# A change to a kernel

A Trainium2 kernel in raw Bass. Each change is traced through the code before it is run; then its result is given, and at the end why.

## The inputs

From the reference program:

~~~python
kernel_name = 'mk_prb_d2_jaxref_r8_c2f5c0'
~~~

The reference program's inputs, by name, type and shape:

~~~text
L0_attn_x: float32 [4, 512, 256]
L0_attn_wq: float32 [256, 256]
L0_attn_bq: float32 [256]
L0_attn_wk: float32 [256, 256]
L0_attn_bk: float32 [256]
L0_attn_wv: float32 [256, 256]
L0_attn_bv: float32 [256]
L0_attn_wo: float32 [256, 256]
L0_attn_bo: float32 [256]
L0_ffn_router_weight: float32 [32, 256]
L0_ffn_e_bias: float32 [32]
L0_ffn_Wg: float32 [32, 176, 256]
L0_ffn_Wu: float32 [32, 176, 256]
L0_ffn_Wd: float32 [32, 256, 176]
L0_ffn_sWg: float32 [352, 256]
L0_ffn_sWu: float32 [352, 256]
L0_ffn_sWd: float32 [256, 352]
L1_attn_Wq: float32 [16, 256]
L1_attn_Wk: float32 [16, 256]
L1_attn_Wog: float32 [256, 256]
L1_attn_Wig: float32 [256, 256]
L1_attn_g_weight: float32 [256]
L1_ffn_gate_weight: float32 [8, 256]
L1_ffn_gate_w: float32 [8, 176, 256]
L1_ffn_up_w: float32 [8, 176, 256]
L1_ffn_down_w: float32 [8, 256, 176]
L1_ffn_sh_gate_w: float32 [352, 256]
L1_ffn_sh_up_w: float32 [352, 256]
L1_ffn_sh_down_w: float32 [256, 352]
~~~

## The kernel

This version passes the check below. Parts that the changes do not touch are left out, as marked.

~~~python
from contextlib import ExitStack
import numpy as np
import concourse.bass as bass
from concourse import mybir
F32 = mybir.dt.float32
F32R = mybir.dt.float32r
I32 = mybir.dt.int32
U32 = mybir.dt.uint32
ALU = mybir.AluOpType
ACT = mybir.ActivationFunctionType
AX_X = mybir.AxisListType.X
P = 128
D = 256
KD = D // P
BATCH, SEQ = 4, 512
T = BATCH * SEQ
BLK = 512
NBLK = T // BLK
NT = T // P
HT = NT // 2
HEAD = 16
NH = P // HEAD
LN_EPS = 1e-5
TINY = 1e-8
E0, G0, F0 = 32, 8, 176
TOPG0, TOPK0, SCALE0 = 4, 8, 2.5
E1, G1, F1 = 8, 4, 176
TOPG1, TOPK1 = 2, 2
SHARED = 2 * F0
SC = 3
FH = F0 // 2
PAIRS = HT * P * TOPK0
NB = PAIRS // P + E0 - 1
SLOTS = NB * P
ALL_BLOCKS = 2 * NB
XB_RING, WD_RING, YB_RING, YK_RING = 4, 3, 3, 6
# ... lines 37 to 42 stand in the diff
TILES1 = -(-(E1 * F1 + SHARED) // P)
KC1 = 2 * E1 + 1
UNITS1 = 4 * TILES1
CH = 32
NCH = SEQ // CH
GLA_SCALE = float(HEAD) ** -0.5
QUARTERS = 4
C_ID, C_HEADS, C_CAUSAL, C_NEGL, C_START = 0, P, 2 * P, 3 * P, 4 * P
C_TRI = C_START + SEQ
C_EPS = C_TRI + G1 * G1
C_HSEL = C_EPS + 1
C_THR = C_HSEL + NH
C_PIDX = C_THR + HT
C_ALL = C_PIDX + 1
V_BQ, V_GW, V_ROUTE0 = 0, 2, 4
V_ROUTE1 = V_ROUTE0 + KD * E0
V_ALL = V_ROUTE1 + KD * E1
R_BKV, R_BO, R_EB = 0, 2 * D, 3 * D
R_ALL = R_EB + E0
KVW = P + 2
SW = P + NH
STD_AT, WIDTH_AT, LOGITS_AT, ROUTE_AT = 0, 2, 6, 7
COMB_AT = ROUTE_AT + 6
KQ_AT = 9
DECAY_AT = 12
CHUNKS_AT = 18
MEAN_AT = CHUNKS_AT + NCH
OUT_AT = MEAN_AT + NBLK
LAST_STEP = OUT_AT + 3 * NBLK
COMBINE0_AT = NB + 8
PREP0_AT = COMBINE0_AT + SCATTERS
COMBINE1 = 5
PREP1_AT = -(-SCATTERS // COMBINE1)
SPLIT1_AT = NB + 72
SLOT_SUMS_AT = (2, 9)
EXPERT_ROW_AT = (12, 14)
def needed(n):
    return n > 0
def build(nc, x_nat, w_attn, sh_gu, sh_dn, wgu0, wdn0, vecs, rows, consts, w_gla, moe1, expand1, out_t):
    with ExitStack() as ctx:
        def sem(name):
            return ctx.enter_context(nc.semaphore(name))
        def f(ap):
            return ap.bitcast(F32)
        banks = ctx.enter_context(nc.psum_tensor("banks", [P, 8, BLK], F32))
        bank = [banks[:, i, :] for i in range(8)]
        def region(start, limit):
            cursor = [start]
            def at(name, shape, dt=F32):
                size = 4
                for n in shape[1:]:
                    size *= n
                t = nc.alloc_sbuf_tensor_at(name, shape, dt, offset=cursor[0])
                cursor[0] += -(-size // 32) * 32
                assert cursor[0] <= limit, (name, cursor[0], limit)
                return t
            return at
        BASE, END = 4224, 229368 // 32 * 32
        XN_AT = BASE
        ACC_AT = XN_AT + 16384
        TOK_AT = ACC_AT + 16384
        W_AT = TOK_AT + 16384
        HI_AT = W_AT + E0 * EXPERT_BYTES
        SP_AT = HI_AT + 2 * 16384
        WD_AT = SP_AT + 14080
        YK_AT = WD_AT + WD_RING * 2 * D * 4
        SMALL_AT = YK_AT + YK_RING * D * 4
        main = region(XN_AT, SP_AT)
        xn = main("xn", [P, KD, T])
        acc = main("acc", [P, NT, D])
        tok = main("tok", [P, NT, D])
        wgu = main("wgu", [P, E0, KD, 2 * F0])
        xn_hi = main("xn_hi", [P, KD, T], F32R)
        xn_lo = main("xn_lo", [P, KD, T], F32R)
        small = region(SMALL_AT, END)
        cst = small("cst", [P, C_ALL])
        vec = small("vec", [P, V_ALL])
        row = small("row", [P, R_ALL])
        mean_w = small("mean_w", [P, P])
        ones = small("ones", [P, P])
# ... lines 123 to 125 left out
        slot_idx = small("slot_idx", [P, NT, TOPK0], U32)
        wk = small("wk", [P, NT, TOPK0])
# ... lines 128 to 143 left out
        yb = own("yb", [P, YB_RING, D])
# ... lines 145 to 147 left out
        w0 = early("w0", [P, KD, 4 * D])
        shw = early("shw", [P, KD, 2 * SHARED])
        shd = early("shd", [P, SC, D])
        kv = early("kv", [P, 2, 4, 4, KVW])
        kvx = early("kvx", [P, 4, D])
        qf = early("qf", [P, 2, 2, BLK])
        qx = early("qx", [P, 2, BLK])
        state = early("state", [P, 2, SW])
        inv = early("inv", [P, 2, NH])
        a_nat = early("a_nat", [P, 4, D])
        at_ = early("a_turned", [P, KD, BLK])
        wk_eq = early("wk_eq", [P, HT, TOPK0, E0])
        score = early("score", [P, NT, E0])
        pick = early("pick", [P, NT, E0])
        rep = early("rep", [P, NT, E0])
        group = early("group", [P, NT, G0])
        rank = early("rank", [P, NT, G0])
        top = early("top", [P, NT, 8])
        tot = early("tot", [P, NT, 1])
        mask = early("mask", [P, 2, E0, HT])
        upto = early("upto", [P, E0, HT])
        slot = early("slot", [P, 2, HT, E0])
        n_blocks = early("n_blocks", [P, 2, E0])
        ends = early("ends", [P, 2, E0])
        bases = early("bases", [P, 2, E0])
        is_end = early("is_end", [P, 2, E0])
        e_col = early("e_col", [P, 2, 1])
        top_slot = early("top_slot", [P, NT, TOPK0])
        beside = region(SP_AT, WD_AT)
        sh_s = beside("sh_s", [P, 2, SHARED])
        sh_h = beside("sh_h", [P, 2, SHARED])
        sh_t = beside("sh_t", [P, 2, SC, P])
        pairs_ = beside("pairs_", [P, 2, 2, HT, G0, 2])
        over = beside("over", [P, E0, HT])
        reset = beside("reset", [P, E0, HT])
        zeros = region(YK_AT, SMALL_AT)("zeros", [P, FILL_ROWS * D])
        late = region(W_AT, HI_AT)
        w_raw = late("w_raw", [P, 2, 3 * D])
        e_raw = late("e_raw", [P, 2, P])
        e_sel = late("e_sel", [P, 2, P], F32R)
        w_gu_hi = late("w_gu_hi", [P, 2, 2 * D], F32R)
        w_gu_lo = late("w_gu_lo", [P, 2, 2 * D], F32R)
        w_dn_hi = late("w_dn_hi", [P, 2, D], F32R)
        w_dn_lo = late("w_dn_lo", [P, 2, D], F32R)
        gate = late("gate", [P, 2, BLK])
        h_hi = late("h_hi", [P, 2, BLK], F32R)
        h_lo = late("h_lo", [P, 2, BLK], F32R)
        kq_at = W_AT + 32768
        kq = region(kq_at, HI_AT)
        kq_hi = kq("kq_hi", [P, KD, 2, BATCH, P], F32R)
        kq_lo = kq("kq_lo", [P, KD, 2, BATCH, P], F32R)
        gla = region(kq_at, HI_AT)
        q_bd = gla("q_bd", [P, NCH, BATCH, CH])
        k_bd = gla("k_bd", [P, NCH, BATCH, CH])
        e_bd = gla("e_bd", [P, NCH, BATCH, CH])
        og_hi = gla("og_hi", [P, KD, 2 * D], F32R)
        og_lo = gla("og_lo", [P, KD, 2 * D], F32R)
        rec_q = gla("rec_q", [P, SEQ])
        rec_k = gla("rec_k", [P, SEQ])
        run = gla("run", [P, SEQ])
        x_chunk = gla("x_chunk", [P, 2, KD, BATCH, CH])
        sc = gla("sc", [P, 2, P])
        ke = gla("ke", [P, 2, P])
        v_nat = gla("v_nat", [P, 2, D])
        s_st = gla("s_st", [P, 2, D])
        a_hi = gla("a_hi", [P, KD, 2, BLK], F32R)
        free_sp = region(SP_AT, WD_AT)
        a_lo = free_sp("a_lo", [P, KD, 2, BLK], F32R)
        std = free_sp("std", [P, 2, BLK])
        w1_raw = region(WD_AT, YK_AT)("w1_raw", [P, KD, 2 * HEAD + 2 * D])
        og_gate = w1_raw[:].rearrange("p k n -> p (k n)")[:, 0:KD * BLK].rearrange("p (k n) -> p k n", k=KD)
        turned = region(TOK_AT, W_AT)("turned", [P, QUARTERS, 2, D])
        free_tok = region(TOK_AT, W_AT)
        square = free_tok("square", [P, 2, KD, BLK])
        comb_t = free_tok("comb_t", [KC1, T], F32R)
        xg = [nc.dram_tensor(f"xg{h}", (SLOTS, D), F32).ap() for h in range(2)]
        yg = [nc.dram_tensor(f"yg{h}", (SLOTS, D), F32).ap() for h in range(2)]
        x_in = [sem(f"x_in{c}") for c in range(NBLK)]
        const_in = sem("const_in")
        rows_in = sem("rows_in")
        shared_in = sem("shared_in")
        w0_in = sem("w0_in")
        w_in = [sem(f"w_in{c}") for c in range(len(W_CHUNKS))]
        fill_in = [sem(f"fill_in{h}") for h in range(2)]
        scat_in = [sem(f"scat_in{h}") for h in range(2)]
        xb_in = [sem(f"xb_in{s}") for s in range(XB_RING)]
        wd_in = [sem(f"wd_in{s}") for s in range(WD_RING)]
        y_st = [sem(f"y_st{s}") for s in range(YB_RING)]
        yk_in = [sem(f"yk_in{s}") for s in range(YK_RING)]
        gla_in = sem("gla_in")
        raw_in = [sem(f"raw_in{b}") for b in range(2)]
        stored = sem("stored")
        const_made = sem("const_made")
        zeros_made = sem("zeros_made")
        bo_added = sem("bo_added")
        var_done = sem("var_done")
        std_done = sem("std_done")
        nat_normed = sem("nat_normed")
        width_tp = sem("width_tp")
        normed = sem("normed")
        logits_done = sem("logits_done")
        score_done = sem("score_done")
        upto_done = sem("upto_done")
        slot_mm = sem("slot_mm")
        slots_done = sem("slots_done")
        expert_done = sem("expert_done")
        table_mm = sem("table_mm")
        table_done = sem("table_done")
        wk_done = sem("wk_done")
        sh_gate_mm = sem("sh_gate_mm")
        sh_up_mm = sem("sh_up_mm")
        sh_silu = sem("sh_silu")
        sh_hid = sem("sh_hid")
        sh_tp = sem("sh_tp")
        sh_turned = sem("sh_turned")
        sh_dn_mm = sem("sh_dn_mm")
        sh_added = sem("sh_added")
        kv_mm = sem("kv_mm")
        kv_biased = sem("kv_biased")
        kv_min = sem("kv_min")
        kv_exped = sem("kv_exped")
        kv_full = sem("kv_full")
        q_mm = sem("q_mm")
        q_biased = sem("q_biased")
        q_min = sem("q_min")
        q_exped = sem("q_exped")
        q_full = sem("q_full")
        state_mm = sem("state_mm")
        state_masked = sem("state_masked")
        ratio_mm = sem("ratio_mm")
        attn_nat = sem("attn_nat")
        attn_tp = sem("attn_tp")
        attn_turned = sem("attn_turned")
        projected = sem("projected")
        attn_added = sem("attn_added")
        x_tp = sem("x_tp")
        xt_done = sem("xt_done")
        gu_mm = sem("gu_mm")
        sg_done = sem("sg_done")
        hid_done = sem("hid_done")
        ht_tp = sem("ht_tp")
        ht_done = sem("ht_done")
        d_mm = sem("d_mm")
        y_done = sem("y_done")
        combined = sem("combined")
        var1_done = sem("var1_done")
        std1_done = sem("std1_done")
        nat1_normed = sem("nat1_normed")
        width1_tp = sem("width1_tp")
        normed1 = sem("normed1")
        acc_tp = sem("acc_tp")
        acc_turned = sem("acc_turned")
        norm_hi = sem("norm_hi")
        norm_lo = sem("norm_lo")
        logits1_done = sem("logits1_done")
        score1_done = sem("score1_done")
        softmax_exp = sem("softmax_exp")
        comb_done = sem("comb_done")
        comb_tp = sem("comb_tp")
        comb_t_done = sem("comb_t_done")
        gu_hi_done = sem("gu_hi_done")
        gu_lo_done = sem("gu_lo_done")
        dn_hi_done = sem("dn_hi_done")
        dn_lo_done = sem("dn_lo_done")
        cw_mm = sem("cw_mm")
        gate_mm = sem("gate_mm")
        up_mm = sem("up_mm")
        down_mm = sem("down_mm")
        silu_done = sem("silu_done")
        weighted = sem("weighted")
        hid1_done = sem("hid1_done")
        h_hi_done = sem("h_hi_done")
        h_lo_done = sem("h_lo_done")
        acc_read = sem("acc_read")
        gla_split = sem("gla_split")
        gla_kq_mm = sem("gla_kq_mm")
        gla_act = sem("gla_act")
        gla_ready = sem("gla_ready")
        decays_done = sem("decays_done")
        bd_clear = sem("bd_clear")
        rms_used = sem("rms_used")
        chunk_in = sem("chunk_in")
        v_tp = sem("v_tp")
        v_done = sem("v_done")
        sc_mm = sem("sc_mm")
        sc_done = sem("sc_done")
        upd_mm = sem("upd_mm")
        s_done = sem("s_done")
        o_mm = sem("o_mm")
        o_done = sem("o_done")
        o_hi_done = sem("o_hi_done")
        o_lo_done = sem("o_lo_done")
        osq_done = sem("osq_done")
        ms_mm = sem("ms_mm")
        rms_std = sem("rms_std")
        diag_done = sem("diag_done")
        spread_mm = sem("spread_mm")
        y_added = sem("y_added")
        go_mm = sem("go_mm")
        go_silu = sem("go_silu")
        y1_done = sem("y1_done")
        chain = sem("chain")
        pool_chain = sem("pool_chain")
        state_clear = sem("state_clear")
        block = ctx.enter_context(nc.Block())
        def blk(c):
            return slice(c * BLK, (c + 1) * BLK)
        def stores_before(n, s):
            return len(range(s, n, YB_RING))
        def whole(ap):
            return ap.rearrange("p a n -> p (a n)")
        @block.sync
        def _(sp):
            def tokens_in(c):
                sp.dma_start(acc[:, 4 * c:4 * c + 4, :], x_nat[blk(c), :].rearrange("(j p) d -> p j d", p=P))\
                    .then_inc(x_in[c], 16)
# ... lines 364 to 369 stand in the diff
                sp.dma_start(wgu[:, first:last], wgu0[:, first:last]).then_inc(w_in[c], 16)
            tokens_in(0)
            sp.dma_start(cst[:], consts).then_inc(const_in, 16)
            tokens_in(1)
            sp.dma_start(vec[:], vecs).then_inc(rows_in, 16)
            sp.dma_start(row[:], rows.partition_broadcast(P)).then_inc(rows_in, 16)
            sp.dma_start(shw[:], sh_gu).then_inc(shared_in, 16)
            tokens_in(2)
            tokens_in(3)
            sp.dma_start(shd[:], sh_dn).then_inc(shared_in, 16)
            sp.wait_ge(zeros_made, 1)
            fill(0)
            sp.dma_start(w0[:], w_attn).then_inc(w0_in, 16)
            experts_in(0)
            fill(1)
# ... lines 385 to 392 stand in the diff
                    sp.wait_ge(scat_in[h], 16 * SCATTERS)
                if needed(g - XB_RING + 1):
                    sp.wait_ge(x_tp, g - XB_RING + 1)
                sp.dma_start(xb[:, g % XB_RING, :], xg[h][b * P:(b + 1) * P, :]).then_inc(xb_in[g % XB_RING], 16)
            def down_weights(g):
                h, b = divmod(g, NB)
                e = sp.value_load(table[0:1, h, b:b + 1], min_val=0, max_val=E0 - 1)
                if needed(g - WD_RING + 1):
                    sp.wait_ge(d_mm, g - WD_RING + 1)
                sp.dma_start(wd[:, g % WD_RING].rearrange("p a n -> p (a n)"),
                             wdn0[bass.ds(e, 1), :, :].rearrange("a p n -> p (a n)"))\
                    .then_inc(wd_in[g % WD_RING], 16)
            def block_out(g):
                h, b = divmod(g, NB)
                sp.wait_ge(y_done, g + 1)
                sp.dma_start(yg[h][b * P:(b + 1) * P, :], yb[:, g % YB_RING, :]).then_inc(y_st[g % YB_RING], 16)
            def load_tile(n, m):
                sp.dma_start(w_raw[:, n % 2, :], moe1[m]).then_inc(raw_in[n % 2], 16)
                sp.dma_start(e_raw[0:KC1, n % 2, :], expand1[m]).then_inc(raw_in[n % 2], 16)
            for g in range(4):
# ... lines 413 to 418 stand in the diff
                if g + 2 < ALL_BLOCKS:
# ... lines 420 to 425 stand in the diff
                    load_tile(1, 1)
            block_out(ALL_BLOCKS - 1)
            sp.wait_ge(d_mm, ALL_BLOCKS)
            sp.dma_start(w1_raw[:], w_gla).then_inc(gla_in, 16)
            for n in range(2, 2 * TILES1):
                sp.wait_ge(dn_lo_done, n - 1)
                sp.wait_ge(gu_lo_done, n - 1)
                load_tile(n, n % TILES1)
            for c in range(NBLK):
                sp.wait_ge(y_added, c + 1)
                sp.dma_start(out_t[:, 4 * c:4 * c + 4].rearrange("p t k n -> p (t k n)"),
                             acc[:, 4 * c:4 * c + 4, :].rearrange("p t n -> p (t n)")).then_inc(stored, 16)
            sp.wait_ge(stored, 16 * NBLK)
        @block.gpsimd
        def _(pool):
            v = nc.gpsimd
            v.memset(zeros[:], 0.0).then_inc(zeros_made, 1)
            v.memset(mean_w[:], 1.0 / D)
            v.memset(ones[:], 1.0)
            v.memset(over[:], 1.0)
            v.memset(reset[:], 1.0).then_inc(pool_chain, 1)
            pool.wait_ge(pool_chain, 1)
            v.memset(reset[:, :, 0:1], 0.0).then_inc(const_made, 1)
            v.memset(kv[:, :, :, :, P:KVW], 1.0).then_inc(const_made, 1)
            pool.wait_ge(rows_in, 32)
            for c in range(NBLK):
                pool.wait_ge(nat_normed, c + 1)
                x = acc[:, 4 * c:4 * c + 4, :]
                v.tensor_tensor(x, x, row[:, R_BO:R_BO + D].unsqueeze(1).to_broadcast([P, 4, D]), ALU.add)\
                    .then_inc(bo_added, 1)
            for h in range(2):
                pool.wait_ge(slots_done, h + 1)
# ... lines 458 to 463 stand in the diff
                for s in range(YB_RING):
                    pool.wait_ge(y_st[s], 16 * stores_before(NB * (h + 1), s))
                for i in range(SCATTERS):
                    n = SCATTERS * h + i
                    t, k = HT * h + i // TOPK0, i % TOPK0
                    if n >= YK_RING:
                        pool.wait_ge(combined, n - YK_RING + 1)
                    pool.indirect_dma_start(yk[:, n % YK_RING, :], None, yg[h],
                                            bass.IndirectOffsetOnAxis(ap=slot_idx[:, t, k:k + 1], axis=0))\
                        .then_inc(yk_in[n % YK_RING], 16)
            def norm_parts(h):
                for q in range(QUARTERS):
                    n = QUARTERS * h + q + 1
                    cols = slice((8 * h + 2 * q) * P, (8 * h + 2 * q + 2) * P)
                    pool.wait_ge(normed1, n)
                    v.tensor_copy(xn_hi[:, :, cols], xn[:, :, cols]).then_inc(norm_hi, 1)
                    pool.wait_ge(norm_hi, n)
                    v.tensor_tensor(xn_lo[:, :, cols], xn[:, :, cols], f(xn_hi[:, :, cols]),
                                    ALU.subtract).then_inc(norm_lo, 1)
            outputs_in(0)
            norm_parts(0)
            outputs_in(1)
            pool.wait_ge(gu_mm, ALL_BLOCKS)
            v.memset(f(kq_hi[:]), 0.0)
            v.memset(f(kq_lo[:]), 0.0)
            v.memset(e_bd[:], 0.0).then_inc(pool_chain, 1)
            pool.wait_ge(gla_in, 16)
            v.tensor_copy(og_hi[:], w1_raw[:, :, 2 * HEAD:]).then_inc(pool_chain, 1)
            pool.wait_ge(pool_chain, 3)
            raw = w1_raw[:, :, 0:2 * HEAD].rearrange("p k (w h) -> p k w h", w=2)
            for b in range(BATCH):
                part = (slice(None), slice(None), slice(None), b, slice(32 * b, 32 * b + HEAD))
                v.tensor_copy(kq_hi[part], raw).then_inc(pool_chain, 1)
            v.tensor_tensor(og_lo[:], w1_raw[:, :, 2 * HEAD:], f(og_hi[:]), ALU.subtract).then_inc(gla_split, 1)
            pool.wait_ge(pool_chain, 3 + BATCH)
            for b in range(BATCH):
                part = (slice(None), slice(None), slice(None), b, slice(32 * b, 32 * b + HEAD))
                v.tensor_tensor(kq_lo[part], raw, f(kq_hi[part]), ALU.subtract).then_inc(gla_split, 1)
            norm_parts(1)
            pool.wait_ge(gla_kq_mm, 2)
            v.memset(q_bd[:], 0.0)
            v.memset(k_bd[:], 0.0).then_inc(bd_clear, 1)
            def chunk_values(i):
                if i >= 2:
                    pool.wait_ge(v_tp, i - 1)
                v.tensor_copy(x_chunk[:, i % 2], xn[:].rearrange("p k (b c s) -> p c k b s", b=BATCH, s=CH)[:, i])\
                    .then_inc(chunk_in, 1)
            chunk_values(0)
            chunk_values(1)
            v.memset(s_st[:, 0, :], 0.0).then_inc(state_clear, 1)
            for i in range(2, NCH):
                chunk_values(i)
            for c in range(NBLK + 1):
                if c < NBLK:
                    pool.wait_ge(o_hi_done, c + 1)
                    if c >= 2:
                        pool.wait_ge(go_mm, 2 * (c - 1))
                    v.tensor_tensor(a_lo[:, :, c % 2, :], xn[:, :, blk(c)], f(a_hi[:, :, c % 2, :]),
                                    ALU.subtract).then_inc(o_lo_done, 1)
                if c >= 1:
                    b = c - 1
                    pool.wait_ge(y1_done, c)
                    pool.wait_ge(acc_read, 4 if b < 2 else 8)
                    x = acc[:, 4 * b:4 * b + 4, :].rearrange("p t (k n) -> p k t n", k=KD)
                    v.tensor_tensor(x, x, xn[:, :, blk(b)].rearrange("p k (t n) -> p k t n", n=P),
                                    ALU.add).then_inc(y_added, 1)
        @block.tensor
        def _(pe):
            eye = cst[:, C_ID:C_ID + P]
            everything = slice(None)
            def to_width(c, k):
                pe.wait_ge(nat_normed, c + 1)
                if c >= 1:
                    pe.wait_ge(normed, 2 * c + k - 1)
                for j in range(4):
                    mm = pe.transpose(bank[6 + k][:, j * P:(j + 1) * P],
                                      tok[:, 4 * c + j, k * P:(k + 1) * P], eye)
                mm.then_inc(width_tp, 1)
            def logits0(h):
                pe.wait_ge(rows_in, 32)
                pe.wait_ge(normed, 4 * h + 4)
                for t in range(HT):
                    for k in range(KD):
                        mm = pe.matmul(bank[7][:, t * E0:(t + 1) * E0],
                                       xn[:, k, (HT * h + t) * P:(HT * h + t + 1) * P],
# ... lines 549 to 563 left out
            def expert_row(h):
                pe.wait_ge(expert_done, h + 1)
                pe.matmul(bank[7][0:1, 3 * P:3 * P + NB], e_col[:, h, :], cst[:, C_ID:C_ID + NB],
# ... lines 567 to 605 left out
            for t in range(NT):
# ... lines 607 to 618 left out
                if t in SLOT_SUMS_AT:
                    slot_sums(SLOT_SUMS_AT.index(t))
                if t in EXPERT_ROW_AT:
                    expert_row(EXPERT_ROW_AT.index(t))
# ... lines 623 to 692 left out
            def block_up(g, k):
                h, b = divmod(g, NB)
                if k == 0:
# ... lines 696 to 699 left out
                    for c, (first, _) in enumerate(W_CHUNKS):
# ... lines 701 to 951 left out
        def _(act):
# ... lines 953 to 1035 left out
            def block_result(g):
                act.wait_ge(d_mm, g + 1)
                if g >= YB_RING:
                    act.wait_ge(y_st[g % YB_RING], 16 * (g // YB_RING))
                v.copy(yb[:, g % YB_RING, :], bank[7][:, 0:D]).then_inc(y_done, 1)
# ... lines 1041 to 1166 left out
        def _(dve):
# ... lines 1168 to 1187 left out
            def norm_apply(c):
                dve.wait_ge(std_done, c + 1)
                link(v.reciprocal(rstd[:, 4 * c:4 * c + 4], rstd[:, 4 * c:4 * c + 4]))
                for t in range(4 * c, 4 * c + 4):
                    last = normalise(t, tok[:, t, :])
# ... lines 1193 to 1274 left out
            def expert_table(h):
                dve.wait_ge(table_mm, h + 1)
                v.tensor_copy(table[0:1, h, 0:NB], bank[7][0:1, 3 * P:3 * P + NB]).then_inc(table_done, 1)
            def slot_weights(h):
                tiles = slice(HT * h, HT * h + HT)
                shape = [P, HT, TOPK0, E0]
# ... lines 1281 to 1414 left out
            def combine0(n):
                t, k = divmod(n, TOPK0)
# ... lines 1417 to 1422 left out
                if k == TOPK0 - 1:
# ... lines 1424 to 1594 left out
            def beside_unit(u, end):
                if end == 1:
                    for n in range(COMBINE1 * u, min(COMBINE1 * (u + 1), SCATTERS)):
                        combine0(SCATTERS + n)
# ... lines 1599 to 1629 left out
            for g in range(ALL_BLOCKS):
# ... lines 1631 to 1633 left out
                if 0 <= g - COMBINE0_AT < SCATTERS:
# ... lines 1635 to 1645 left out
def _constants():
    c = np.zeros((P, C_ALL), np.float32)
# ... lines 1648 to 1661 left out
def _selectors(tiles, experts, width):
    e = np.zeros((2 * experts + 1, tiles * P), np.float32)
# ... lines 1664 to 1670 left out
def _feature_tiles(tiles, gates, ups, downs, sg, su, sd):
    def rows(w, s):
        a = np.zeros((tiles * P, D), np.float32)
# ... lines 1674 to 1682 left out
def _shared_down(w):
    out = np.zeros((P, SC, D), np.float32)
# ... lines 1685 to 1688 left out
def kernel(**inputs):
# ... lines 1690 to 1692 left out
    vecs = np.zeros((P, V_ALL), np.float32)
# ... lines 1694 to 1725 left out
~~~

## The check

Each version is built for the chip and then run in the instruction-level simulator with its race detector on. The run must end, and the outputs must be finite and agree with the reference within bounds. A version can fail by a data race, a semaphore race, a deadlock, NaN or inf, wrong values, a read of memory that it has not written, or a refusal by the build. The simulator fills memory that was never written with NaN and refuses most reads of bytes that still belong to an earlier tile. The race detector takes semaphore waits and drains, with what follows from them, as order. Queue order serves between TensorE's matmuls and transposes, except in the row-tile case below; on another engine it does not order a compute instruction's write after an earlier compute instruction's read, whatever the distance. It also counts as data races, when nothing orders them, two engines on one PSUM bank and 32-partition quadrant, reads included; two matmuls from different row tiles of one tiling mode into one bank and quadrant; and two Pool instructions in which different Q7 cores both read or both write the same 16 partitions, the cores being counted from each operand's start partition. A wait on an engine's compute instruction covers its earlier compute instructions. Most reads of SBUF or PSUM bytes last written under another tensor's name are refused, padding included.

## Change 1, to the kernel above

~~~diff
--- before.py
+++ after.py
@@ -37,6 +37,7 @@
 FILL_ROWS = 5
 FILLS = SLOTS // (P * FILL_ROWS)
 SCATTERS = HT * TOPK0
+FILL_DEPTH, SCATTER_DEPTH = 2, 6
 W_EARLY = 13
 W_CHUNKS = ((0, W_EARLY), (W_EARLY, 19), (19, 26), (26, E0))
 EXPERT_BYTES = KD * 2 * F0 * 4
@@ -364,6 +365,8 @@
             def fill(h):
                 rows_ = xg[h].rearrange("(n p r) d -> n p (r d)", p=P, r=FILL_ROWS)
                 for n in range(FILLS):
+                    if n >= FILL_DEPTH:
+                        sp.wait_ge(fill_in[h], 16 * (n - FILL_DEPTH + 1))
                     sp.dma_start(rows_[n], zeros[:]).then_inc(fill_in[h], 16)
             def experts_in(c):
                 first, last = W_CHUNKS[c]
@@ -385,8 +388,6 @@
             sp.wait_ge(attn_added, NT)
             sp.wait_ge(wk_done, 2)
             sp.wait_ge(table_done, 2)
-            for c in range(1, len(W_CHUNKS)):
-                experts_in(c)
             def block_rows(g):
                 h, b = divmod(g, NB)
                 if b == 0:
@@ -413,6 +414,7 @@
                 block_rows(g)
             for g in range(2):
                 down_weights(g)
+            experts_in(1)
             for g in range(ALL_BLOCKS):
                 if g >= 1:
                     block_out(g - 1)
@@ -420,6 +422,8 @@
                     down_weights(g + 2)
                 if g + 4 < ALL_BLOCKS:
                     block_rows(g + 4)
+                if g in (4, 10):
+                    experts_in(2 + (4, 10).index(g))
                 if g == SPLIT1_AT - 4:
                     sp.wait_ge(gu_mm, NB + 64)
                     load_tile(0, 0)
@@ -458,6 +462,9 @@
                 pool.wait_ge(fill_in[h], 16 * FILLS)
                 for t in range(HT * h, HT * h + HT):
                     for k in range(TOPK0):
+                        n = TOPK0 * (t - HT * h) + k
+                        if n >= SCATTER_DEPTH:
+                            pool.wait_ge(scat_in[h], 16 * (n - SCATTER_DEPTH + 1))
                         pool.indirect_dma_start(xg[h], bass.IndirectOffsetOnAxis(ap=slot_idx[:, t, k:k + 1], axis=0),
                                                 tok[:, t, :], None).then_inc(scat_in[h], 16)
             def outputs_in(h):
~~~

### Trace

1. The hunks in order.
 - Constants: `FILL_DEPTH, SCATTER_DEPTH = 2, 6`.
 - `fill(h)`: a new SP wait on `fill_in[h]` before fill n >= 2. It concerns DRAM `xg[h]` and SBUF `zeros`.
 - The loop `experts_in(1..3)` is removed from its place after `table_done`.
 - `experts_in(1)` now follows four `block_rows` and two `down_weights`.
 - `experts_in(2)` is issued at g = 4 and `experts_in(3)` at g = 10. These touch `wgu` and `w_in[1..3]`.
 - Pool scatter loop: a new index n and a new wait on `scat_in[h]` for n >= 6.

2. Sizes. PAIRS = 8 * 128 * 8 = 8192. NB = 64 + 31 = 95. SLOTS = 12160. FILLS = 12160 / 640 = 19. SCATTERS = 64. No SBUF tensor is added, so space does not change.

3. `fill(0)` by hand. n = 0 and n = 1 issue `sp.dma_start(rows_[n], zeros[:]).then_inc(fill_in[h], 16)` with no wait between them. At n = 2, SP runs `sp.wait_ge(fill_in[0], 16)`. Up to then two DMAs are outstanding and can bring 32.
 Can the value 16 come from anything but fill 0? The Trainium skill on DMA (why a DMA increments its semaphore by 16) states that each participating engine posts its own +1 and that two DMAs in flight on one semaphore can jointly meet a wait meant for the first. Ten increments of fill 0 and six of fill 1 meet it.
 The same skill's queue section says completion is not FIFO per issuing engine, so the common SP queue gives no rescue.

4. Middle and last trips. At n = 9 the wait is 16 * 8 = 128, with fills 0 to 8 issued (up to 144). Fill 8 may supply part of the 128 while fill 7 is incomplete. At n = 18 the wait is 272, with 288 issued. Every new wait, 17 per half, is below the total already issued, so different increments can meet it. This follows the program text and not a rare timing.

5. Does this also leave data unordered? The fills write disjoint `rows_[n]` and only read `zeros`. Pool's `pool.wait_ge(fill_in[h], 16 * FILLS)` asks for 304, the full total, before any scatter. The data order survives; the fault lies in the semaphore alone.

6. Scatter loop. For h = 0, n runs 0 to 63, since n = 8 * (t - 0) + k; for h = 1, t - 8 gives the same range. At n = 6 the wait is `scat_in[h] >= 16` with six scatters issued (96). At n = 30 it is 400 against 480. At n = 63 it is 928 against 1008. Every one of these 58 waits per half can be met by a mix of the last six scatters. SWDGE posts the +1 from all 16 engines, so the same ambiguity holds.
 SP's `sp.wait_ge(scat_in[h], 16 * SCATTERS)` asks for 1024, all of them, and closes the data side of `xg`.

7. Do the printed waits of the passing version have this form? `rows_in` is awaited at 32 after two DMAs, `stored` at 64 after four. `xb_in`, `wd_in`, `y_st` and `yk_in` are arrays, one semaphore per slot. For `y_st`, `block_result` waits `16 * (g // YB_RING)` before writing `yb`. The next store into that slot needs `y_done`, which follows that wait, so only one store per semaphore is outstanding. The rings are closed this way; the new depth waits have no such split.

8. Do the moved expert loads overwrite live bytes? `wgu` shares its range with the `early` tensors by address. The waits `attn_added`, `wk_done` and `table_done` stay ahead of all the moved loads, so each load has at least its old order after those readers. At the other end, `load_tile(0, 0)` writes `w_raw` at W_AT at g = 163, after `gu_mm >= NB + 64` = 159. Chunks 1 to 3 cover experts 13 and up and were issued by g = 10; moving them does not weaken that wait.

9. Could the moved loads deadlock? At g = 4 SP has passed `block_out(3)`, which needs `y_done >= 4`; at g = 10 it has passed `block_out(9)`. If PE needed chunk 2 or 3 before those blocks, the two would hang. The chunk condition in `block_up` is left out. If it goes by block index against `first`, chunks 2 and 3 are needed at blocks 19 and 26, well after the issue points. The printed lines show no hang.

10. Do the new throttles hang? Each waits on DMAs that its own queue already issued, with `zeros_made` or the full fill behind them. Their totals reach the values, so they end. SP stalls before `w0` for longer, but no fill needs a later SP load.

11. Weighing. The certain fault is the form of the new waits: `fill_in[0] >= 16` with two fills in flight is met by mixed increments, and it comes first in SP's order, before the scatter waits repeat it. Data ordering and values look intact because the final waits are totals. A hang from the chunk move is the lesser possibility. The forecast is a semaphore race at the second-deep fill wait.

Verdict before the run: it fails with a semaphore race (chance of passing: 7 in 100).

### Result

The version failed with a semaphore race.

~~~text
SemaphoreRace: SP (I-166) waits for semaphore $112 fill_in0 >= 16, which can be met by SP (I-163) (incremented it to 16) and also by SP (I-164) (incremented it to 32): on hardware the wait may pass after either.
~~~

## Trying a fix

Step 3 found it: the wait of I-166 for 16 on fill_in0 counts neither I-163 nor I-164 alone; step 6 has the same slip on scat_in. Waiting for everything issued, at batch ends only, keeps both depths and every total.

~~~diff
--- before.py
+++ after.py
@@ -366,6 +366,6 @@
                 rows_ = xg[h].rearrange("(n p r) d -> n p (r d)", p=P, r=FILL_ROWS)
                 for n in range(FILLS):
-                    if n >= FILL_DEPTH:
-                        sp.wait_ge(fill_in[h], 16 * (n - FILL_DEPTH + 1))
+                    if n and n % FILL_DEPTH == 0:
+                        sp.wait_ge(fill_in[h], 16 * n)
                     sp.dma_start(rows_[n], zeros[:]).then_inc(fill_in[h], 16)
             def experts_in(c):
@@ -464,6 +464,6 @@
                     for k in range(TOPK0):
                         n = TOPK0 * (t - HT * h) + k
-                        if n >= SCATTER_DEPTH:
-                            pool.wait_ge(scat_in[h], 16 * (n - SCATTER_DEPTH + 1))
+                        if n and n % SCATTER_DEPTH == 0:
+                            pool.wait_ge(scat_in[h], 16 * n)
                         pool.indirect_dma_start(xg[h], bass.IndirectOffsetOnAxis(ap=slot_idx[:, t, k:k + 1], axis=0),
                                                 tok[:, t, :], None).then_inc(scat_in[h], 16)
~~~

Before fill or scatter n, exactly 16 * n has been issued, so each wait needs every earlier DMA, and later increments are ordered after it. At most two fills and six scatters stay outstanding per half; totals 304 and 1024 remain. No semaphore is added. The remaining risk is the moved expert loads: if the left-out condition in block_up needs a chunk before SP issues it, a deadlock follows. Likely it goes by block index, so a pass is expected. Chance of passing: 88 in 100.

The patched version passed the check.

The run confirms that the two batch waits pass, though not on a chip, and that the moved expert loads do not hang; the chunk condition in `block_up` was guessed. The patch cures the ambiguity with more order than the depths need: fill 2 now also waits for fill 1, and scatter 6 for scatters 1 to 5. It gives up that overlap. The scatter hunk was not tested alone.

## Why change 1 failed

A wait on a shared semaphore is sound when it asks for everything issued so far and the increments that it does not count are ordered after it, as they are when the waiting engine itself issues them. The Trainium skill on DMA states that, of two DMAs in flight on one semaphore, the later one's increments can fill the count meant for the earlier. The kernel before the change had only the totals, 304 and 1024.

On a chip the early pass is real, but by the code it only loosens the throttle. Fills write disjoint rows and only read `zeros`, Pool still waits for 304 before scattering, and SP for 1024 before reading `xg`. The kernel before the change had no throttle and relied on those totals. So only the checker objects; not run on a chip.

The trace in hindsight. Step 3 decided it. The counts in steps 3, 4 and 6 hold: 128 against 144, 272 against 288, 17 fill waits and 58 scatter waits per half.

Step 7's "The rings are closed this way" is shown in print for `y_st`; for `xb_in`, `wd_in` and `yk_in` the consumers' waits are left out. Step 8 rests on the left-out definition of the `early` region, and step 9 on the left-out chunk condition in `block_up`, which it says. The patched version keeps the moved expert loads, so in the simulator they neither hang nor race. By the code the scatter waits had the same fault; no message named them, and the patched version mends them too.

To carry over. When a change throttles DMAs with a wait below the total already issued on one shared semaphore, count how many can be in flight at that wait. The wait is ambiguous if a DMA that it does not count can be in flight together with one that it counts. It is sound if the uncounted DMAs are ordered after the wait, or after the increments that it counts. Either wait for the whole total at batch ends, which gives up some overlap, or use one semaphore per in-flight slot, which keeps a rolling window.
